# Building the transposed destination one-hot on the vector engine from a broadcast row of window-relative indices, in place of tensor-engine transposes

A Trainium2 kernel in raw Bass, reviewed for correctness before it was run.

## The reference

~~~python
import numpy as np
import jax
import jax.numpy as jnp
def _softmax(x, axis=-1):
    return jax.nn.softmax(x, axis=axis)
def _gelu(x):
    return jax.nn.gelu(x, approximate=True)
def _silu(x):
    return jax.nn.silu(x)
def _sigmoid(x):
    return jax.nn.sigmoid(x)
def _layernorm(x, axis=-1, eps=1e-05):
    m = jnp.mean(x, axis=axis, keepdims=True)
    v = jnp.var(x, axis=axis, keepdims=True)
    return (x - m) / jnp.sqrt(v + eps)
def _scatter_add(tgt, idx, src, axis=0):
    return tgt.at[idx].add(src)
def _segment_sum(src, seg, n):
    return jax.ops.segment_sum(src, seg, n)
kernel_name = 'mk_gnn_resnorm_d2_gnn_r8_65776c'
def setup_inputs(seed: int=0):
    np.random.seed(seed)
    _w = jnp.asarray
    def _rec_inputs():
        import jax
        import jax.numpy as jnp
        _gk = jax.random.key(seed)
        x = -0.0003713 + 1 * jax.random.normal(jax.random.fold_in(_gk, 1), (6250, 128), jnp.float32)
        src = jax.random.randint(jax.random.fold_in(_gk, 2), (100000,), 0, 6250, jnp.int32)
        dst = jnp.minimum((6250 * jax.random.uniform(jax.random.fold_in(_gk, 3), (100000,)) ** 2.0).astype(jnp.int32), 49999)
        _o = jnp.argsort(dst, stable=True)
        src = src[_o]
        dst = dst[_o]
        edge_attr_128 = 2.93046e-05 + 1.00006 * jax.random.normal(jax.random.fold_in(_gk, 11), (100000, 128), jnp.float32)
        edge_attr_16 = 0.000268479 + 0.999861 * jax.random.normal(jax.random.fold_in(_gk, 12), (100000, 16), jnp.float32)
        edge_weight = jax.random.uniform(jax.random.fold_in(_gk, 14), (100000,), jnp.float32, 0.0, 9.99999)
        return (x, src, dst, edge_attr_128, edge_attr_16, edge_weight)
    x, src, dst, edge_attr_128, edge_attr_16, edge_weight = _rec_inputs()
    def _L0_gnn_setup():
        import jax, jax.numpy as jnp
        import numpy as np
        N_NODES = 12500
        N_EDGES = 80000
        HIDDEN = 128
        FILTERS = 128
        RADIAL = 50
        CUTOFF = 10.0
        def _linear_params(key, d_in, d_out):
            kw, kb = jax.random.split(key)
            bound = 1.0 / np.sqrt(d_in)
            W = jax.random.uniform(kw, (d_in, d_out), jnp.float32, -bound, bound)
            b = jax.random.uniform(kb, (d_out,), jnp.float32, -bound, bound)
            return (W, b)
        def _gaussian_smearing(d):
            offsets = jnp.linspace(0.0, CUTOFF, RADIAL, dtype=d.dtype)
            coeff = -0.5 / (offsets[1] - offsets[0]) ** 2
            diff = d[:, None] - offsets[None, :]
            return jnp.exp(coeff * diff * diff)
        key = jax.random.key(seed)
        ks = jax.random.split(key, 12)
        x = jax.random.normal(ks[0], (N_NODES, HIDDEN), jnp.float32)
        edge_index = jax.random.randint(ks[1], (2, N_EDGES), 0, N_NODES, jnp.int64 if jax.config.jax_enable_x64 else jnp.int32)
        edge_attr = jax.random.normal(ks[2], (N_EDGES, 16), jnp.float32)
        distances = jax.random.uniform(ks[3], (N_EDGES,), jnp.float32, 0.0, CUTOFF)
        Wm1, bm1 = _linear_params(ks[4], 2 * HIDDEN + RADIAL, FILTERS)
        Wm2, bm2 = _linear_params(ks[5], FILTERS, FILTERS)
        Wm3, bm3 = _linear_params(ks[6], FILTERS, HIDDEN)
        Wu1, bu1 = _linear_params(ks[7], 2 * HIDDEN, HIDDEN)
        Wu2, bu2 = _linear_params(ks[8], HIDDEN, HIDDEN)
        Wi1, bi1 = _linear_params(ks[9], HIDDEN, HIDDEN)
        Wi2, bi2 = _linear_params(ks[10], HIDDEN, HIDDEN)
        return {'x': x, 'edge_index': edge_index, 'edge_attr': edge_attr, 'distances': distances, 'Wm1': Wm1, 'bm1': bm1, 'Wm2': Wm2, 'bm2': bm2, 'Wm3': Wm3, 'bm3': bm3, 'Wu1': Wu1, 'bu1': bu1, 'Wu2': Wu2, 'bu2': bu2, 'Wi1': Wi1, 'bi1': bi1, 'Wi2': Wi2, 'bi2': bi2}
    _L0_gnn_all = _L0_gnn_setup()
    _L0_gnn_in = {k: v for k, v in _L0_gnn_all.items() if k in ('Wm1', 'bm1', 'Wm2', 'bm2', 'Wm3', 'bm3', 'Wu1', 'bu1', 'Wu2', 'bu2', 'Wi1', 'bi1', 'Wi2', 'bi2')}
    del _L0_gnn_all
    def _L1_gnn_setup():
        import jax, jax.numpy as jnp
        import numpy as np
        C = 1.0
        MIN_NORM = 1e-15
        BALL_EPS = 0.004
        def _norm(v):
            return jnp.maximum(jnp.linalg.norm(v, axis=-1, keepdims=True), MIN_NORM)
        def artanh(y):
            return jnp.arctanh(jnp.clip(y, -1.0 + 1e-07, 1.0 - 1e-07))
        def logmap0(p, c):
            sqrt_c = c ** 0.5
            pn = _norm(p)
            return p / (sqrt_c * pn) * artanh(sqrt_c * pn)
        def expmap0(u, c):
            sqrt_c = c ** 0.5
            un = _norm(u)
            return jnp.tanh(sqrt_c * un) * u / (sqrt_c * un)
        def proj(x, c):
            xn = _norm(x)
            maxnorm = (1.0 - BALL_EPS) / c ** 0.5
            return jnp.where(xn > maxnorm, x / xn * maxnorm, x)
        key = jax.random.key(seed)
        k1, k2, k3, k4 = jax.random.split(key, 4)
        N, E, F = (12500, 80000, 128)
        x = 0.01 * jax.random.normal(k1, (N, F), dtype=jnp.float32)
        adj = jax.random.randint(k2, (2, E), 0, N, dtype=jnp.int64)
        edge_attr = jax.random.normal(k3, (E, F), dtype=jnp.float32)
        att_w = jax.random.normal(k4, (1, 3 * F), dtype=jnp.float32) * (1.0 / np.sqrt(3 * F))
        att_b = jnp.zeros((1,), dtype=jnp.float32)
        return {'x': x, 'adj': adj, 'edge_attr': edge_attr, 'att_w': att_w, 'att_b': att_b}
    _L1_gnn_all = _L1_gnn_setup()
    _L1_gnn_in = {k: v for k, v in _L1_gnn_all.items() if k in ('att_w', 'att_b')}
    del _L1_gnn_all
    return {'x': x, 'src': src, 'dst': dst, 'edge_attr_128': edge_attr_128, 'edge_attr_16': edge_attr_16, 'edge_weight': edge_weight, 'L0_gnn_Wm1': _L0_gnn_in['Wm1'], 'L0_gnn_bm1': _L0_gnn_in['bm1'], 'L0_gnn_Wm2': _L0_gnn_in['Wm2'], 'L0_gnn_bm2': _L0_gnn_in['bm2'], 'L0_gnn_Wm3': _L0_gnn_in['Wm3'], 'L0_gnn_bm3': _L0_gnn_in['bm3'], 'L0_gnn_Wu1': _L0_gnn_in['Wu1'], 'L0_gnn_bu1': _L0_gnn_in['bu1'], 'L0_gnn_Wu2': _L0_gnn_in['Wu2'], 'L0_gnn_bu2': _L0_gnn_in['bu2'], 'L0_gnn_Wi1': _L0_gnn_in['Wi1'], 'L0_gnn_bi1': _L0_gnn_in['bi1'], 'L0_gnn_Wi2': _L0_gnn_in['Wi2'], 'L0_gnn_bi2': _L0_gnn_in['bi2'], 'L1_gnn_att_w': _L1_gnn_in['att_w'], 'L1_gnn_att_b': _L1_gnn_in['att_b']}
def reference(x, src, dst, edge_attr_128, edge_attr_16, edge_weight, L0_gnn_Wm1, L0_gnn_bm1, L0_gnn_Wm2, L0_gnn_bm2, L0_gnn_Wm3, L0_gnn_bm3, L0_gnn_Wu1, L0_gnn_bu1, L0_gnn_Wu2, L0_gnn_bu2, L0_gnn_Wi1, L0_gnn_bi1, L0_gnn_Wi2, L0_gnn_bi2, L1_gnn_att_w, L1_gnn_att_b):
    import jax
    import jax.numpy as jnp
    def _L0_gnn_ref(x, edge_index, edge_attr, distances, Wm1, bm1, Wm2, bm2, Wm3, bm3, Wu1, bu1, Wu2, bu2, Wi1, bi1, Wi2, bi2):
        import jax, jax.numpy as jnp
        import numpy as np
        N_NODES = 12500
        N_EDGES = 80000
        HIDDEN = 128
        FILTERS = 128
        RADIAL = 50
        CUTOFF = 10.0
        def _linear_params(key, d_in, d_out):
            kw, kb = jax.random.split(key)
            bound = 1.0 / np.sqrt(d_in)
            W = jax.random.uniform(kw, (d_in, d_out), jnp.float32, -bound, bound)
            b = jax.random.uniform(kb, (d_out,), jnp.float32, -bound, bound)
            return (W, b)
        def _gaussian_smearing(d):
            offsets = jnp.linspace(0.0, CUTOFF, RADIAL, dtype=d.dtype)
            coeff = -0.5 / (offsets[1] - offsets[0]) ** 2
            diff = d[:, None] - offsets[None, :]
            return jnp.exp(coeff * diff * diff)
        silu = jax.nn.silu
        radial = _gaussian_smearing(distances)
        row, col = (edge_index[0], edge_index[1])
        edge_features = jnp.concatenate([x[row], x[col], radial], axis=-1)
        h = silu(edge_features @ Wm1 + bm1)
        h = silu(h @ Wm2 + bm2)
        messages = h @ Wm3 + bm3
        out = jax.ops.segment_sum(messages, col, num_segments=x.shape[0])
        u = silu(jnp.concatenate([x, out], axis=-1) @ Wu1 + bu1)
        u = u @ Wu2 + bu2
        u = silu(u @ Wi1 + bi1)
        return u @ Wi2 + bi2
    def _L1_gnn_ref(x, adj, edge_attr, att_w, att_b):
        import jax, jax.numpy as jnp
        import numpy as np
        C = 1.0
        MIN_NORM = 1e-15
        BALL_EPS = 0.004
        def _norm(v):
            return jnp.maximum(jnp.linalg.norm(v, axis=-1, keepdims=True), MIN_NORM)
        def artanh(y):
            return jnp.arctanh(jnp.clip(y, -1.0 + 1e-07, 1.0 - 1e-07))
        def logmap0(p, c):
            sqrt_c = c ** 0.5
            pn = _norm(p)
            return p / (sqrt_c * pn) * artanh(sqrt_c * pn)
        def expmap0(u, c):
            sqrt_c = c ** 0.5
            un = _norm(u)
            return jnp.tanh(sqrt_c * un) * u / (sqrt_c * un)
        def proj(x, c):
            xn = _norm(x)
            maxnorm = (1.0 - BALL_EPS) / c ** 0.5
            return jnp.where(xn > maxnorm, x / xn * maxnorm, x)
        N = x.shape[0]
        src, dst = (adj[0], adj[1])
        xt = logmap0(x, C)
        xs = xt[src]
        feats = jnp.concatenate([xs, xt[dst], edge_attr], axis=-1)
        adj_att = jax.nn.sigmoid(feats @ att_w.T + att_b)
        ones = jnp.ones((src.shape[0], 1), dtype=xt.dtype)
        agg_add = jax.ops.segment_sum(xs * adj_att, src, num_segments=N)
        cnt_src = jnp.maximum(jax.ops.segment_sum(ones, src, num_segments=N), 1.0)
        cnt_dst = jnp.maximum(jax.ops.segment_sum(ones, dst, num_segments=N), 1.0)
        mean_src = jax.ops.segment_sum(edge_attr, src, num_segments=N) / cnt_src
        mean_dst = jax.ops.segment_sum(edge_attr, dst, num_segments=N) / cnt_dst
        support_t = xt + agg_add + mean_src + mean_dst
        return proj(expmap0(support_t, C), C)
    edge_index = jnp.stack([src, dst])
    x = _layernorm(x + _L0_gnn_ref(x, edge_index, edge_attr_16, edge_weight, L0_gnn_Wm1, L0_gnn_bm1, L0_gnn_Wm2, L0_gnn_bm2, L0_gnn_Wm3, L0_gnn_bm3, L0_gnn_Wu1, L0_gnn_bu1, L0_gnn_Wu2, L0_gnn_bu2, L0_gnn_Wi1, L0_gnn_bi1, L0_gnn_Wi2, L0_gnn_bi2), axis=-1)
    x = _layernorm(x + _L1_gnn_ref(x, edge_index, edge_attr_128, L1_gnn_att_w, L1_gnn_att_b), axis=-1)
    return x
_drawn_inputs = setup_inputs
def setup_inputs(seed=0):
    import zlib
    import numpy as np
    out = dict(_drawn_inputs(seed))
    spreads = {}
    factors = {'edge_attr_128': 8.0,
     'edge_weight': 64.0,
     'L0_gnn_Wm1': 2.855,
     'L0_gnn_bm1': 25.737,
     'L0_gnn_bm2': 5.577,
     'L0_gnn_bu1': 26.791,
     'L0_gnn_bu2': 7.192,
     'L0_gnn_bi1': 4.473,
     'L1_gnn_att_w': 64.0}
    for name, (base, spread) in spreads.items():
        noise = np.random.default_rng([zlib.crc32(name.encode()), seed]).standard_normal(out[name].shape)
        drawn = base * np.exp(spread * noise) if base else spread * noise
        out[name] = jnp.asarray(drawn.astype(out[name].dtype))
    for name, factor in factors.items():
        out[name] = (out[name] * factor).astype(out[name].dtype)
    return out
~~~

## The kernel before

This version passed the check below.

Parts that the change does not touch are left out, as marked.

~~~python
N, E, H = 6250, 100000, 128
P = 128
NB = 49
NP = NB * P
ME = 512
M = 196
LASTB = E - ME
MASKED = (M * ME - E) // 4
TR = 6400
K = 4
RAD = 50
GRP = 4
W = 128
TOP = NP - W
NE, NGP, NOD, NST = 5, 3, 6, 5
FORCE = None
def edge0(m):
    return min(m * ME, LASTB)
class Plan:
    SEMS = {}
    def __init__(self, nc, ctx, prefix):
        self.nc, self.ctx, self.prefix = nc, ctx, prefix
        self.queues = {k: [] for k in ("pe", "act", "dve", "pool", "sp")}
        self.counts, self.owner = {}, {}
    def op(self, eng, fn, *waits, inc=None, n=1):
        if inc is not None:
            if inc not in self.counts:
                self.SEMS[self.prefix + inc] = self.ctx.enter_context(self.nc.semaphore(self.prefix + inc))
                self.counts[inc], self.owner[inc] = 0, eng
            assert self.owner[inc] == eng, inc
            self.counts[inc] += n
        self.queues[eng].append((fn, [w for w in waits if w is not None], inc, n))
        return self.at(inc) if inc is not None else None
    def at(self, inc):
        return (self.prefix + inc, self.counts[inc]) if inc in self.counts else None
    def run(self, eng, e, seen):
        for fn, waits, inc, n in self.queues[eng]:
# ... lines 38 to 41 left out
            ins = fn()
            if inc is not None:
                ins.then_inc(self.SEMS[self.prefix + inc], n)
def gnn_kernel(nc, A, out):
# ... lines 46 to 49 left out
    ALU, ACT, AX = mybir.AluOpType, mybir.ActivationFunctionType, mybir.AxisListType
    V, S, T, G, SP = nc.vector, nc.scalar, nc.tensor, nc.gpsimd, nc.sync
    COEFF = -0.5 / (10.0 / 49.0) ** 2
    ctx = ExitStack()
    with ctx:
        pc = Plan(nc, ctx, "c_")
        op = pc.op
        def sb(name, shape, dt=f32):
            return ctx.enter_context(nc.sbuf_tensor(name, shape, dt))
        def dr(name, shape, dt=f32):
            return nc.dram_tensor(name, shape, dt, kind="Internal").ap()
        class Region:
            def __init__(self, name, size):
                self.t, self.size, self.off = sb(name, [P, size]), size, 0
            def take(self, shape, dt=f32):
                n = 1
                for k in shape:
                    n *= k
                words = n if dt != bf16 else n // 2
                assert self.off + words <= self.size
                v = self.t[:, self.off:self.off + words]
                self.off += words
                if dt != f32:
                    v = v.bitcast(dt)
                if len(shape) == 2:
                    v = v.rearrange("p (a b) -> p a b", a=shape[0])
                if len(shape) == 3:
                    v = v.rearrange("p (a b c) -> p a b c", a=shape[0], b=shape[1])
                return v
        banks = [ctx.enter_context(nc.psum_tensor(f"bank{i}", [P, 512], f32)) for i in range(8)]
        rx, rt, ra = Region("rx", 6400), Region("rt", NP), Region("ra", 2 * NP)
        x_sb = rx.t[:, 0:NB * H].rearrange("p (b f) -> p b f", b=NB)
        xT = rt.t[:, :]
        acch, acce = ra.t[:, 0:NP], ra.t[:, NP:2 * NP]
        cst = sb("cst", [P, 264])
        ident, iota = cst[:, 0:128], cst[:, 128:256]
        thr, wcol, dummy, noff = (cst[:, 256 + i:257 + i] for i in range(4))
        identb = sb("identb", [P, P], bf16)
        iotab = sb("iotab", [P, P], bf16)
        onesb = sb("onesb", [P, P], bf16)
        zerob = sb("zerob", [P, 160], bf16)
        lo = {k: sb("lo_" + k, [P, 4, M]) for k in "sd"}
        hi = {k: sb("hi_" + k, [P, 4, M]) for k in "sd"}
        mds = sb("mds", [P, 4, M])
        gis = sb("gis", [P, 4, M], i32)
        rel = sb("rel", [P, 4, M])
        ce = sb("ce", [P, 4, M])
        baser = sb("baser", [1, M + 1], i32)
        wm1a = sb("wm1a", [P, 2, H])
        wc = [sb(f"wc{i}", [P, H]) for i in range(2)]
        wm2 = sb("wm2", [P, H])
        wu1 = sb("wu1", [P, 2, H])
# ... lines 102 to 107 left out
        bias3 = sb("bias3", [P, 4, H], bf16)
        bm2r = sb("bm2r", [P, 4, H], bf16)
        attw = sb("attw", [P, 3, H])
        attb = sb("attb", [P, 1])
        acc = sb("acc", [P, 3, NB])
        rcnt = sb("rcnt", [P, 2, NB])
        mv = sb("mv", [P, NB, 2])
        nb = [sb(f"nb{i}", [P, NB]) for i in range(7)]
        ab = [sb(f"ab{i}", [P, NB]) for i in range(2)]
        abp = sb("abp", [P, 2, 3, NB], bf16)
        bt = sb("bt", [P, NB, 4], bf16)
        ring = Region("ring", 17000)
        zerof = ring.t[:, 17000 - H:17000]
        ring.size -= H
        ptab, qtab = dr("ptab", [NP, 3 * H], bf16), dr("qtab", [NP, 3 * H], bf16)
        btab = dr("btab", [NP, 4], bf16)
        tabs = {k: [dr(f"tab_{k}{i}", [TR, H]) for i in range(K)] for k in ("s", "h", "d")}
        rows = ra.take([2, 2, 512], i32)
        rlo, rhi = ra.take([2, 512], i32), ra.take([2, 512], i32)
        rlf, rhf = ra.take([2, 512]), ra.take([2, 512])
        wm3, wu2, wi1 = ra.take([H]), ra.take([H]), ra.take([H])
        wtr = ra.take([2, H])
        bm3r = ra.take([H])
        mn, mx, bs = ra.take([2]), ra.take([2]), ra.take([2])
        bsr = ra.take([2, P])
        ones1 = ra.take([1])
        brow, bres, bpart = ra.take([4, H])[0:1], ra.take([2, 4 * H])[0:1], ra.take([3, 4 * H], bf16)[0:1]
        assert ra.off <= 2 * NP
        stg = [ring.take([2, 2, 3 * H], bf16) for _ in range(NST)]
        stf = [ring.take([2, 256]) for _ in range(NST)]
        ring.off = 0
        def load(dst, src, eng="sp", name="ld"):
            e = {"sp": SP, "act": S}[eng]
            return op(eng, lambda: e.dma_start(dst, src), inc=f"{name}_{eng}", n=16)
        z0 = op("dve", lambda: V.memset(zerof, 0.0), inc="z0")
        zr = op("dve", lambda: V.memset(rows[64:128, :, 1, :], 0), inc="zr")
        for t, v in ((wc[0][:, :], 0.0), (wc[1][:, :], 0.0), (bias3[:, :, :], 0.0), (bm2r[:, :, :], 0.0), (zerob[:, :], 0.0),
                     (onesb[:, :], 1.0), (ones1, 1.0), (bt[:, :, :], 0.0)):
            z1 = op("dve", lambda t=t, v=v: V.memset(t, v), inc="z0")
        for j, nm in enumerate(("bm1", "bm2", "bu1", "bi2")):
            load(brow[0:1, j, :], A["L0_gnn_" + nm].rearrange("(o f) -> o f", o=1), name="brow")
        load(cst[:, :], A["consts"], "act", "cst")
        for u, name in enumerate(("src", "dst")):
            a = A[name]
            for r, (e0, n, p0, j) in enumerate(((0, P, 0, 0), (P * ME, 67, 0, 1), (LASTB, 1, 67, 1))):
                op("sp", lambda a=a, u=u, e0=e0, n=n, p0=p0, j=j: SP.dma_start(
                    rows[p0:p0 + n, u, j, :], a[e0:e0 + n * ME].rearrange("(m e) -> m e", e=ME)), zr, inc="ri" + name, n=16)
        full = NB - 1
        zx = op("dve", lambda: V.memset(x_sb[96:128, full, :], 0.0), inc="z0")
        for b0 in range(0, full, 12):
            op("act", lambda b0=b0: S.dma_start(x_sb[:, b0:b0 + 12, :],
                                                A["x"][b0 * P:(b0 + 12) * P, :].rearrange("(b p) f -> p b f", p=P)),
               inc="lx", n=16)
        op("act", lambda: S.dma_start(x_sb[0:N - full * P, full, :], A["x"][full * P:N, :]), zx, inc="lx", n=16)
        load(wm1a[:, :, :], A["L0_gnn_Wm1"][0:256, :].rearrange("(a p) f -> p a f", p=P))
        load(wm3, A["L0_gnn_Wm3"])
# ... lines 164 to 169 left out
        load(wi2[:, :], A["L0_gnn_Wi2"])
        load(attw[:, :, :].rearrange("p a f -> p (a f)"), A["L1_gnn_att_w"].to_broadcast([P, 3 * H]))
        load(attb[:, :], A["L1_gnn_att_b"].rearrange("(o f) -> o f", o=1).to_broadcast([P, 1]))
        for i in range(2):
            op("sp", lambda i=i: SP.dma_start(wc[i][64 * i:64 * i + RAD, :], A["L0_gnn_Wm1"][256:256 + RAD, :]), z1,
               inc="ld_sp", n=16)
        wld, cld = pc.at("ld_sp"), pc.at("cst_act")
        def table_zeros(k):
            def piece(i, j):
# ... lines 179 to 183 left out
        c0 = op("dve", lambda: V.tensor_copy(iotab[:, :], iota), inc="c0")
        cur, t = brow.rearrange("o a f -> o (a f)"), None
        for k in range(3):
            c1 = op("dve", lambda k=k, cur=cur: V.tensor_copy(bpart[0:1, k, :], cur), t, pc.at("brow_sp"), inc="c1")
            if k < 2:
                nxt = bres[0:1, k, :]
                t = op("dve", lambda k=k, cur=cur, nxt=nxt: V.tensor_tensor(nxt, cur, bpart[0:1, k, :], ALU.subtract), c1,
                       inc="c1")
                cur = nxt
        for k in range(3):
            b3 = op("sp", lambda k=k: SP.dma_start(bias3[k:k + 1, :, :].rearrange("o a f -> o (a f)"), bpart[0:1, k, :]),
                    c1, z1, inc="b3", n=16)
        tcp = {}
        nt = 0
        for u, (k, name) in enumerate((("s", "src"), ("d", "dst"))):
            ri = pc.at("ri" + name)
            r = rows[:, u]
            op("dve", lambda r=r: V.tensor_single_scalar(rlo, r, 127, ALU.bitwise_and), ri, tcp.get("cv"), inc="r0")
            d0 = op("dve", lambda r=r: V.tensor_single_scalar(rhi, r, 7, ALU.logical_shift_right), inc="r0")
            op("dve", lambda: V.tensor_copy(rlf, rlo), d0, tcp.get("pe"), inc="r0")
            d0 = tcp["cv"] = op("dve", lambda: V.tensor_copy(rhf, rhi), inc="r0")
            for j, (n, m0) in enumerate(((P, 0), (M - P, P))):
                for srcr, dstc in ((rlf, lo[k]), (rhf, hi[k])):
                    bk = banks[1 + nt % 4]
                    for s in range(4):
                        v = srcr[0:n, j, :].rearrange("m (e s) -> m s e", s=4)[:, s, :]
                        t = op("pe", lambda v=v, bk=bk, s=s, n=n: T.transpose(bk[:, s * P:s * P + n], v, ident[0:n, 0:n]),
                               d0, cld, tcp.get(nt - 4), inc="rt")
                    tcp[nt] = op("dve", lambda bk=bk, dstc=dstc, n=n, m0=m0: V.tensor_copy(
                        dstc[:, :, m0:m0 + n], bk[:, :].rearrange("p (s m) -> p s m", s=4)[:, :, 0:n]), t, inc="r1")
                    nt += 1
            tcp["pe"] = t
        cols0 = pc.at("r1")
        w = op("dve", lambda: V.scalar_tensor_tensor(out=mds[:, :, :], in0=hi["s"][:, :, :], scalar=128.0,
                                                     in1=lo["s"][:, :, :], op0=ALU.mult, op1=ALU.add), cols0, inc="r2")
        w2 = op("dve", lambda: V.scalar_tensor_tensor(out=rel[:, :, :], in0=hi["d"][:, :, :], scalar=128.0,
                                                      in1=lo["d"][:, :, :], op0=ALU.mult, op1=ALU.add), inc="r2")
        w = op("dve", lambda: V.tensor_copy(gis[:, :, :], mds[:, :, :]), w, inc="r2")
        w = op("dve", lambda: V.tensor_scalar(mds[:, :, :], mds[:, :, :], dummy, None, ALU.subtract), w, inc="r2")
        op("dve", lambda: V.memset(mds[0:MASKED, :, M - 1], 0.0), w, inc="r2")
        for t in (lo["s"], hi["s"], lo["d"], hi["d"]):
            cols = op("dve", lambda t=t: V.memset(t[0:MASKED, :, M - 1], -1.0), w2, inc="r2")
        op("dve", lambda: V.tensor_reduce(mn, rows[:, 1], AX.X, ALU.min), pc.at("ridst"), inc="r3")
        d = op("dve", lambda: V.tensor_reduce(mx, rows[:, 1], AX.X, ALU.max), inc="r3")
        d = op("dve", lambda: V.tensor_scalar(bs, mn, float(TOP), None, ALU.min), d, inc="r3")
        op("dve", lambda: V.tensor_copy(bsr, bs.rearrange("p (a o) -> p a o", o=1).to_broadcast([P, 2, P])), d, inc="r3")
        d = op("dve", lambda: V.tensor_tensor(mx, mx, bs, ALU.subtract), d, inc="r3")
        d = op("dve", lambda: V.tensor_scalar(mx, mx, float(W - 1), None, ALU.is_gt), d, inc="r3")
        for j, n in ((0, P), (1, M - P)):
            op("pe", lambda j=j, n=n: T.matmul(banks[5][:, j * P:j * P + n], bsr[:, j, :], ident[:, 0:n], start=(j == 0),
                                               stop=True, skip_group_check=True), d, cld, inc="rb")
            op("pe", lambda j=j, n=n: T.matmul(banks[6][0:1, j * P:j * P + n], bs[:, j:j + 1], ident[:, 0:n], start=(j == 0),
                                               stop=True, skip_group_check=True), inc="rb")
        for j in range(2):
            t = op("pe", lambda j=j: T.matmul(banks[6][0:1, 256:257], mx[:, j:j + 1], ones1, start=False, stop=(j == 1),
                                              skip_group_check=True), z1, inc="rb")
        d = op("dve", lambda: V.tensor_tensor(rel[:, :, :], rel[:, :, :], banks[5][:, 0:M].rearrange(
            "p (o m) -> p o m", o=1).to_broadcast([P, 4, M]), ALU.subtract), t, w2, inc="r3")
        relr = op("dve", lambda: V.memset(rel[0:MASKED, :, M - 1], -1.0), d, inc="r3")
        op("dve", lambda: V.tensor_copy(baser[0:1, 0:M], banks[6][0:1, 0:M]), inc="r3")
        flag = op("dve", lambda: V.tensor_scalar(baser[0:1, M:M + 1], banks[6][0:1, 256:257], 0.0, None, ALU.is_equal),
                  inc="r3")
        for s in range(4):
            c2 = op("dve", lambda s=s: V.tensor_copy(bm2r[0:3, s, :], bias3[0:3, 1, :]), b3, inc="c2")
        br = op("dve", lambda: V.tensor_copy(bm3r, bcol[:, 0:1].to_broadcast([P, H])), inc="c2")
        for j, w in enumerate((wm3, wu2)):
            t = op("pe", lambda j=j, w=w: T.transpose(banks[7][:, j * P:(j + 1) * P], w, ident), wld, inc="wt")
        d = op("dve", lambda: V.tensor_copy(wtr, banks[7][:, 0:256].rearrange("p (a f) -> p a f", a=2)), t, inc="c3")
        op("pe", lambda: T.matmul(banks[7][:, 0:128], wtr[:, 0, :], wu1[:, 1, :], start=True, stop=True), d, inc="wt")
# ... lines 253 to 260 left out
        for q in range(13):
            nq = min(4, NB - 4 * q)
            bk = banks[1 + q % 2]
            for i in range(nq):
                t = op("pe", lambda q=q, i=i, bk=bk: T.transpose(bk[:, i * P:(i + 1) * P], x_sb[:, 4 * q + i, :], ident),
                       pc.at("lx"), zx, cols0, fr.get(("x", q - 2)), inc="xt")
            fr["x", q] = op("act", lambda q=q, nq=nq, bk=bk: S.copy(xT[:, 4 * q * P:(4 * q + nq) * P], bk[:, 0:nq * P]), t,
                            inc="xtc")
        def table_sums(q):
# ... lines 270 to 353 left out
        def radial_load(pl, g, wb, free):
            h = GRP // 2
            for half in range(2):
                for c in range(h):
                    e0 = edge0(g * GRP + half * h + c)
                    t = pl.op("sp", lambda half=half, c=c, e0=e0: SP.dma_start(
                        wb[64 * half:64 * half + 64, c, :],
                        A["edge_weight"][e0:e0 + ME].rearrange("(o e) -> o e", o=1).to_broadcast([64, ME])), free,
                        inc=f"wb{g % 2}", n=16)
            return t
        def radial_square(pl, wb, loaded):
            return pl.op("act", lambda: S.activation(wb, wb, ACT.Square, bias=noff), loaded, inc="rsq")
        def radial(pl, wb, rd, a, free):
            return pl.op("act", lambda: S.activation(rd.rearrange("p c (s e) -> p c e s", s=4),
                                                     wb.rearrange("p c (e s) -> p c e s", s=4), ACT.Exp, scale=COEFF), a, free,
                         inc="rex")
        pf = Plan(nc, ctx, "f_")
        fo = pf.op
        rx.off = rt.off = ra.off = ring.off = 0
        gp = [rx.take([4, 3 * H], bf16) for _ in range(NGP)]
        rad = [rx.take([2, ME]) for _ in range(2)]
        wbc = [rx.take([2, ME]) for _ in range(2)]
        qw = [ring.take([3 * H], bf16) for _ in range(3)]
        ea = [ring.take([4, H + 1]) for _ in range(NE)]
# ... lines 378 to 380 left out
        ohh = [ring.take([4, P], bf16) for _ in range(4)]
        ohtd = [ring.take([4, P], bf16) for _ in range(3)]
        ohts = [ring.take([8, P], bf16) for _ in range(2)]
        ohlf = [ring.take([4, P]) for _ in range(2)]
        sel = [ring.take([4, P]) for _ in range(2)]
        idf = ring.take([4])
        idx = [ring.take([4], i32) for _ in range(3)]
        mk = ring.take([4, 52])
        oha = [ring.take([4, NB]) for _ in range(2)]
        lg, at = [ring.take([4]) for _ in range(2)], [ring.take([4]) for _ in range(2)]
        bwin = [ring.take([4], bf16) for _ in range(3)]
        at0 = ring.off
        h1 = [ring.take([ME]) for _ in range(2)]
        val = [ring.take([4, H]) for _ in range(2)]
        ring.off = at0
        nu, nt_, nz, nr = [[ring.take([2, H]) for _ in range(2)] for _ in range(4)]
        assert ring.off == at0 + 2048
        rs = [ring.take([4, H + 1]) for _ in range(3)]
        tch = [ra.t[:, i * 2048:(i + 1) * 2048].rearrange("p (k b f) -> p k b f", k=K, b=4) for i in range(3)]
        sup = xT.rearrange("p (b f) -> p b f", b=NB)
        TN = M + 6
        N5 = TN + 29
        PLAIN = N5 + 17 + 3 - M
        items = [("A", m) for m in range(M)] + [("B", m) for m in range(PLAIN)]
        late = 0
        for m in range(PLAIN, M):
            items.append(("BA", m))
            while late * (M - PLAIN) < PLAIN * (m - PLAIN + 1):
                items.append(("T", late))
                late += 1
        k = {}
        free = {}
        for v in ea:
            wready5 = fo("dve", lambda v=v: V.tensor_copy(v[:, :, H:H + 1], wcol.rearrange(
                "p (o b) -> p o b", o=1).to_broadcast([P, 4, 1])), *start, *tabdone, inc="wv")
        zeroing = table_zeros("s")
        def base(e, m):
            return e.value_load(baser[0:1, m:m + 1], min_val=0, max_val=TOP)
        z = fo("pool", lambda: G.memset(ra.t[:, :], 0.0), b3, *start, inc="zacc")
        for r in range(4):
            fo("dve", lambda r=r: V.memset(ohh[r], 0.0), *start, *tabdone, inc="zh")
            zh = pf.at("zh")
            k["ohh", r - 4] = fo("dve", lambda r=r: V.memset(ohh[r][:, :, NB:NB + 3], 1.0), zh, inc="zh")
        def prefetch(i):
            if i >= len(items) or items[i][0] == "T":
                return
            m = items[i][1]
            e0, v = edge0(m), ea[i % NE]
            k["ea", i] = fo("sp", lambda: SP.dma_start(
                v[:, :, 0:H], A["edge_attr_128"][e0:e0 + ME, :].rearrange("(p s) f -> p s f", s=4)), *tabdone,
                *k.get(("eafree", i - NE), ()), inc=f"ea{i % NE}", n=16)
        def gather(i):
            if i >= len(items) or items[i][0] != "A":
                return
            m, v, q = items[i][1], gp[i % NGP], qw[i % 3]
            k["qw", i] = fo("sp", lambda: SP.dma_start(q, qtab[bass.ds(base(SP, m), W), :]), *tabdone,
                            k.get(("h1p", i - 3)), inc=f"qw{i % 3}", n=16)
            for s in range(4):
                k["gp", i] = fo("pool", lambda s=s: G.indirect_dma_start(
                    out=v[:, s, :], out_offset=None, in_=ptab[:, :],
                    in_offset=bass.IndirectOffsetOnAxis(ap=gis[:, s, m:m + 1], axis=0)),
                    cols, *tabdone, pc.at("xt"), k.get(("h1p", i - NGP)), inc=f"gp{i % NGP}", n=16)
        def s0(i):
            kind, m = items[i]
            src = "d" if kind == "A" else "s"
            if kind == "A":
                v = ea[i % NE]
                k["dot"] = fo("dve", lambda: V.tensor_tensor(prod, v[:, :, 0:H], attw[:, 2:3, :].to_broadcast([P, 4, H]), ALU.mult),
                              k["ea", i], k.get("ce"), inc="dot")
                k["eafree", i] = [k["dot"]]
            elif kind in ("BA", "T"):
                q = bwin[i % 3]
                k["bw", i] = fo("sp", lambda: SP.dma_start(q, btab[bass.ds(base(SP, m), W), :]), k["btab"],
                                k.get(("gat", i - 3)), inc=f"bw{i % 3}", n=16)
            o, l, h = ohd[i % NOD], ohl[i % 4], ohh[i % 4]
            for s in range(4):
                fo("dve", lambda s=s: V.tensor_scalar(l[:, s, :], iotab[:, :], lo[src][:, s, m:m + 1], None, ALU.is_equal),
                   *k.get(("olfree", i - 4), ()), inc="ol")
            k["oh", i] = fo("dve", lambda: V.tensor_tensor(
                h[:, :, 0:NB], iota[:, 0:NB].rearrange("p (o b) -> p o b", o=1).to_broadcast([P, 4, NB]),
                hi[src][:, :, m:m + 1].to_broadcast([P, 4, NB]), ALU.is_equal), k.get(("ohh", i - 4)),
                *k.get(("ohhfree", i - 4), ()), inc="ol")
            for s in range(4):
                k["od", i] = fo("dve", lambda s=s: V.tensor_scalar(o[:, s, :], iota, rel[:, s, m:m + 1], None, ALU.is_equal),
                                k.get(("odfree", i - NOD)), *start, inc="od")
            if kind == "A":
                k["ce"] = fo("dve", lambda: V.tensor_reduce(ce[:, :, m], prod, AX.X, ALU.add), k["dot"], inc="ce")
        def s1(i):
            kind, m = items[i]
            o, l, h = ohd[i % NOD], ohl[i % 4], ohh[i % 4]
            if kind != "A":
                bk = banks[1][:, :].bitcast(bf16).rearrange("p (a e) -> p a e", a=8)
                n = 4 if kind == "T" else 8
                for s in range(n):
                    w = l[:, s, :] if s < 4 else h[:, s - 4, :]
                    p = fo("pe", lambda s=s, w=w: T.transpose(bk[:, s, :], w, identb[:, :]), k["oh", i], free.get(1), inc="ots")
                ot = ohts[i % 2]
                free[1] = k["ots", i] = fo("act", lambda: S.copy(ot[:, 0:n, :], bk[:, 0:n, :]), p, k.get(("otsfree", i - 2)),
                                           inc="otsc")
            if kind != "B":
                for s in range(4):
                    p2 = fo("pe", lambda s=s: T.transpose(banks[3][:, s * P:(s + 1) * P], o[:, s, :], ident), k["od", i],
                            free.get(3), inc="otd")
                k["odfree", i] = p2
                od = ohtd[i % 3]
                free[3] = k["otd", i] = fo("act", lambda: S.copy(od.rearrange("p s e -> p (s e)"), banks[3][:, :]), p2,
                                           k.get(("otdfree", i - 3)), inc="otdc")
            if kind != "T":
                bank, c0_ = (banks[7], 0) if kind == "A" else (banks[0], 0)
                for s in range(4):
                    p = fo("pe", lambda s=s: T.matmul(bank[:, c0_:c0_ + NB], l[:, s, :], h[:, s, 0:NB], start=False, stop=False,
                                                      skip_group_check=True), k["oh", i], inc="cnt")
            k["olfree", i] = [p]
            k["ohhfree", i] = [p]
        def s3c(i):
            if items[i][0] in ("BA", "T"):
                f, l = ohlf[i % 2], ohl[i % 4]
                k["olf", i] = fo("act", lambda: S.copy(f, l), k["oh", i], k.get(("smm", i - 2)), inc="olf")
                k["olfree", i] = k["olfree", i] + [k["olf", i]]
        def s2(i):
            kind, m = items[i]
            if kind == "A":
                g, od, q, hh = gp[i % NGP], ohtd[i % 3], qw[i % 3], h1[i % 2]
                bi = (1, 5)[i % 2]
                bk = banks[bi]
                half, c = divmod(m % GRP, GRP // 2)
                rd = rad[(m // GRP) % 2]
                fo("pe", lambda: T.matmul(bk[:, :], wc[half][:, :], rd[:, c, :], start=True, stop=False,
                                          skip_group_check=True), k["rad", m // GRP], free.get(bi), inc="h1p")
                for u in range(3):
                    k["otdfree", i] = fo("pe", lambda u=u: T.matmul(
                        bk[:, :], q[:, u * H:(u + 1) * H], od.rearrange("p s e -> p (s e)"), start=False, stop=False,
                        skip_group_check=True), k["otd", i], k["qw", i], inc="h1p")
                for s in range(4):
                    for u in range(3):
# ... lines 516 to 518 left out
                k["h1p", i] = k["radused", m // GRP] = p
                free[bi] = k["h1", i] = fo("act", lambda: S.activation(hh, bk[:, :], ACT.Silu), p, k.get(("h2p", i - 2)),
                                          inc="h1")
                return
            ot, od, h = ohts[i % 2], ohtd[i % 3], ohh[i % 4]
            if kind != "T":
                sl = sel[i % 2]
                for s in range(4):
# ... lines 527 to 531 left out
                k["otsfree", i] = p
                free[2] = k["sel", i] = fo("act", lambda: S.activation(sl.rearrange("p s e -> p (s e)"), banks[2][:, :],
                                                                       ACT.Relu, bias=neg4[:, :]), p, k.get(("rp", i - 2)),
                                           neg4z, inc="sel")
# ... lines 536 to 696 left out
        def nodes(t):
            if t == TN:
                k["cntd"] = fo("dve", lambda: V.tensor_copy(acc[:, 1, :], banks[7][:, 0:NB]), pf.at("cnt"), inc="cntd")
                free[7] = k["cntd"]
                for b0 in range(0, full, 12):
                    fo("sp", lambda b0=b0: SP.dma_start(x_sb[:, b0:b0 + 12, :], A["x"][b0 * P:(b0 + 12) * P, :].rearrange(
                        "(b p) f -> p b f", p=P)), k["h1p", M - 1], k["rad", M // GRP - 1], inc="x", n=16)
                zz = fo("dve", lambda: V.memset(x_sb[96:128, full, :], 0.0), k["h1p", M - 1], k["rad", M // GRP - 1],
                        inc="cntd")
                k["x"] = fo("sp", lambda: SP.dma_start(x_sb[0:N - full * P, full, :], A["x"][full * P:N, :]), zz, inc="x",
                            n=16)
            for c, f in ((3, n3), (2, n2), (1, n1), (0, n0)):
# ... lines 709 to 715 left out
            if t == N5 + 17:
                log_scale(fdv, fac)
                d = k["abp"] = fdv(lambda: V.tensor_copy(bt[:, :, 0:3], abp[:, 1, :, :].rearrange("p k b -> p b k")))
                k["btab"] = fo("sp", lambda: SP.dma_start(btab.rearrange("(b p) c -> p b c", p=P), bt[:, :, :]), d, inc="bt",
                               n=16)
        def radials(t):
            g, r = divmod(t + 6, GRP)
            if r == 0 and 0 <= g < M // GRP:
                k["wb", g] = radial_load(pf, g, wbc[g % 2], k.get(("rad", g - 2)) or pc.at("xt"))
            g, r = divmod(t + 2, GRP)
            if r == 0 and 0 <= g < M // GRP:
# ... lines 727 to 732 left out
        neg4z = fo("dve", lambda: V.memset(neg4[:, :], -4.0), inc="neg4")
        ni = len(items)
        ATT, ROW, ALL = ("BA", "T"), ("B", "BA"), ("A", "B", "BA", "T")
        STAGES = ((6, ("A",), s4), (3, ATT, s3c), (0, ALL, s0), (6, ("A",), s4b), (3, ROW, s3), (4, ATT, s4s), (5, ("A",), s3), (3, ATT, s2b),
                  (3, ("A",), s2), (2, ("B", "BA", "T"), s2), (1, ALL, s1))
        for t in range(-6, ni + 7):
            for c, kinds, f in STAGES:
                if 0 <= t - c < ni and items[t - c][0] in kinds:
                    f(t - c)
            nodes(t)
            radials(t)
            if 8 <= t < 8 + 4 * len(zeroing) and t % 4 == 0:
                k["tz"] = zeroing[(t - 8) // 4](pf)
            if t + 1 >= 0:
                prefetch(t + 1)
            if t >= 0:
                gather(t)
        dv, ac, rstd = fdv, fac, frstd
        state["dv"] = pf.at("acce")
        dv(lambda: V.tensor_copy(acc[:, 0, :], banks[0][:, 0:NB]), pf.at("cnt"), pf.at("smm"), k.get("idx"), k.get("mkr"))
        dv(lambda: V.tensor_scalar(rcnt[:, :, :], acc[:, 0:2, :], 1.0, None, ALU.max))
        dv(lambda: V.reciprocal(rcnt[:, :, :], rcnt[:, :, :]))
        dv(lambda: V.tensor_scalar(acc[:, 2, :], banks[0][:, 98:147], 1.0, None, ALU.add))
        dv(lambda: V.tensor_tensor(nb[3][:, :], nb[3][:, :], acc[:, 2, :], ALU.mult))
        ready = state["dv"]
        sq = None
        sdone = [k["sc", M - 1, s] for s in range(4)]
        for q in range(13):
            n = min(4, NB - 4 * q)
            tc_ = tch[q % 3]
            for i in range(K):
                tt = fo("sp", lambda i=i, q=q, n=n, tc_=tc_: SP.dma_start(
                    tc_[:, i, 0:n, :], tabs["s"][i][4 * q * P:(4 * q + n) * P, :].rearrange("(b p) f -> p b f", p=P)),
                    *sdone, ready, k.get(("tc", q - 3)), inc=f"tc{q % 3}", n=16)
            bk, bd = banks[1 + q % 2], banks[5 + q % 2]
            for u in range(n):
                p2 = fo("pe", lambda u=u, q=q, bd=bd: T.transpose(bd[:, u * P:(u + 1) * P], acce[:, (4 * q + u) * P:
                                                                  (4 * q + u + 1) * P], ident), ready, k.get(("fm", q - 2)),
                        free.get(5), free.get(6), inc="fd")
            for i in range(K):
                p = fo("pe", lambda i=i, n=n, tc_=tc_, bk=bk: T.matmul(bk[:, 0:n * P], ident, tc_[:, i, 0:n, :], start=(i == 0),
                                                                       stop=(i == K - 1)), tt, k.get(("fs", q - 2)), free.get(1),
                       free.get(2), inc="fs")
            k["tc", q] = p
            for u in range(n):
                b = 4 * q + u
                d = fo("dve", lambda u=u, b=b, bd=bd: V.tensor_scalar(sup[:, b, :], bd[:, u * P:(u + 1) * P],
                                                                      rcnt[:, 1, b:b + 1], None, ALU.mult), p2, inc="f1")
            k["fm", q] = d
            for u in range(n):
# ... lines 783 to 791 left out
            for u in range(n):
                b = 4 * q + u
                sq = fo("act", lambda b=b: S.activation(prod[:, 1, :], sup[:, b, :], ACT.Square, accum_out=nb[1][:, b:b + 1]),
                        e2, sq, inc="fq")
        state["dv"] = e2
# ... lines 797 to 810 left out
        for q in range(13):
# ... lines 812 to 816 left out
            if q < 12:
                o = fo("sp", lambda q=q: SP.dma_start(out[4 * q * P:(4 * q + 4) * P, :].rearrange("(b p) f -> p b f", p=P),
                                                      x_sb[:, 4 * q:4 * q + 4, :]), d, inc="out", n=16)
            else:
                o = fo("sp", lambda: SP.dma_start(out[full * P:N, :], x_sb[0:N - full * P, full, :]), d, inc="out", n=16)
        fo("sp", lambda: SP.nop(), o)
        pg = Plan(nc, ctx, "g_")
        pg.op("sp", lambda: SP.nop())
        block = ctx.enter_context(nc.Block())
        def body(name, e):
            seen = {}
            pc.run(name, e, seen)
            e.wait_ge(Plan.SEMS[flag[0]], flag[1])
            ok = e.value_load(baser[0:1, M:M + 1], min_val=0, max_val=1)
# ... lines 831 to 835 left out
        def _(e):
            body("sp", e)
        @block.gpsimd
        def _(e):
            body("pool", e)
        @block.scalar
        def _(e):
            body("act", e)
        @block.vector
        def _(e):
            body("dve", e)
        @block.tensor
        def _(e):
            body("pe", e)
_INS = ['x', 'src', 'dst', 'edge_attr_128', 'edge_weight', 'L0_gnn_Wm1', 'L0_gnn_bm1', 'L0_gnn_Wm2', 'L0_gnn_bm2',
        'L0_gnn_Wm3', 'L0_gnn_bm3', 'L0_gnn_Wu1', 'L0_gnn_bu1', 'L0_gnn_Wu2', 'L0_gnn_bu2', 'L0_gnn_Wi1', 'L0_gnn_bi1',
        'L0_gnn_Wi2', 'L0_gnn_bi2', 'L1_gnn_att_w', 'L1_gnn_att_b']
def consts():
    import numpy as np
    c = np.zeros((128, 264), np.float32)
    p = np.arange(128)
    c[:, 0:128] = np.eye(128)
    c[:, 128:256] = p[None, :]
    c[:, 256] = 1.25 * 2.0 ** (64 - p)
    c[:, 257] = 2.0 ** (63 - p)
    c[:, 258] = 6250 + p
    off = np.linspace(0.0, 10.0, 50).astype(np.float32)
    c[0:50, 259] = -off
    c[64:114, 259] = -off
    return c
def kernel(**inputs):
    import numpy as _np
    import concourse.bacc as _bacc
    from concourse import mybir as _mybir
    from concourse.bass_utils import run_bass_kernel_spmd as _run
    nc = _bacc.Bacc("TRN2", target_bir_lowering=False, num_devices=1)
    arrays, args = {}, {}
    for name in _INS + ["consts"]:
        a = consts() if name == "consts" else _np.ascontiguousarray(inputs[name])
        arrays[f"in_{name}"] = a
        args[name] = nc.dram_tensor(f"in_{name}", a.shape, _mybir.dt.from_np(a.dtype), kind="ExternalInput").ap()
    out = nc.dram_tensor("out_0", (6250, 128), _mybir.dt.float32, kind="ExternalOutput").ap()
    gnn_kernel(nc, args, out)
    r = _run(nc, [arrays], core_ids=[0])
    return r.results[0]["out_0"]
~~~

## The change

The kernel needs, for each block of 512 edges, a one-hot with window nodes on partitions and edges along the free axis. It used to build the edge-major one-hot, transpose it four times into PSUM and copy it out on the scalar engine. The new version writes the relative destination indices once to a DRAM table `reld`. It then broadcasts one row per block to all partitions and gets the transposed one-hot with a single `is_equal` against a partition-number column, which frees the tensor engine, the scalar engine and PSUM bank 3 of that work. The broadcast rows borrow `ohlf` in the message phase and `h1` in the attention phase, when those buffers are idle.

~~~diff
--- before.py
+++ after.py
@@ -82,9 +82,9 @@
         xT = rt.t[:, :]
         acch, acce = ra.t[:, 0:NP], ra.t[:, NP:2 * NP]
         cst = sb("cst", [P, 264])
         ident, iota = cst[:, 0:128], cst[:, 128:256]
-        thr, wcol, dummy, noff = (cst[:, 256 + i:257 + i] for i in range(4))
+        thr, wcol, dummy, noff, pcol = (cst[:, 256 + i:257 + i] for i in range(5))
         identb = sb("identb", [P, P], bf16)
         iotab = sb("iotab", [P, P], bf16)
         onesb = sb("onesb", [P, P], bf16)
         zerob = sb("zerob", [P, 160], bf16)
@@ -119,16 +119,18 @@
         ring = Region("ring", 17000)
         zerof = ring.t[:, 17000 - H:17000]
         ring.size -= H
         ptab, qtab = dr("ptab", [NP, 3 * H], bf16), dr("qtab", [NP, 3 * H], bf16)
+        reld = dr("reld", [2 * P, ME], bf16)
         btab = dr("btab", [NP, 4], bf16)
         tabs = {k: [dr(f"tab_{k}{i}", [TR, H]) for i in range(K)] for k in ("s", "h", "d")}
         rows = ra.take([2, 2, 512], i32)
         rlo, rhi = ra.take([2, 512], i32), ra.take([2, 512], i32)
         rlf, rhf = ra.take([2, 512]), ra.take([2, 512])
         wm3, wu2, wi1 = ra.take([H]), ra.take([H]), ra.take([H])
         wtr = ra.take([2, H])
         bm3r = ra.take([H])
+        relrow = ra.take([2, ME], bf16)
         mn, mx, bs = ra.take([2]), ra.take([2]), ra.take([2])
         bsr = ra.take([2, P])
         ones1 = ra.take([1])
         brow, bres, bpart = ra.take([4, H])[0:1], ra.take([2, 4 * H])[0:1], ra.take([3, 4 * H], bf16)[0:1]
@@ -226,9 +228,16 @@
         op("dve", lambda: V.tensor_reduce(mn, rows[:, 1], AX.X, ALU.min), pc.at("ridst"), inc="r3")
         d = op("dve", lambda: V.tensor_reduce(mx, rows[:, 1], AX.X, ALU.max), inc="r3")
         d = op("dve", lambda: V.tensor_scalar(bs, mn, float(TOP), None, ALU.min), d, inc="r3")
         op("dve", lambda: V.tensor_copy(bsr, bs.rearrange("p (a o) -> p a o", o=1).to_broadcast([P, 2, P])), d, inc="r3")
+        for j in range(2):
+            rr = op("dve", lambda j=j: V.tensor_scalar(
+                relrow[:, j, :].rearrange("m (s e) -> m e s", s=4), rows[:, 1, j, :].rearrange("m (e s) -> m e s", s=4),
+                bs[:, j:j + 1], None, ALU.subtract), d, inc="r4")
         d = op("dve", lambda: V.tensor_tensor(mx, mx, bs, ALU.subtract), d, inc="r3")
+        for j, n in ((0, P), (1, M - P)):
+            op("sp", lambda j=j, n=n: SP.dma_start(reld[j * P:j * P + n, :], relrow[0:n, j, :]), rr, inc="rd", n=16)
+        reldone = [pc.at("rd")]
         d = op("dve", lambda: V.tensor_scalar(mx, mx, float(W - 1), None, ALU.is_gt), d, inc="r3")
         for j, n in ((0, P), (1, M - P)):
             op("pe", lambda j=j, n=n: T.matmul(banks[5][:, j * P:j * P + n], bsr[:, j, :], ident[:, 0:n], start=(j == 0),
                                                stop=True, skip_group_check=True), d, cld, inc="rb")
@@ -395,8 +404,10 @@
         ring.off = at0
         nu, nt_, nz, nr = [[ring.take([2, H]) for _ in range(2)] for _ in range(4)]
         assert ring.off == at0 + 2048
         rs = [ring.take([4, H + 1]) for _ in range(3)]
+        rb = [ohlf[u // 2].rearrange("p s e -> p (s e)")[:, (u % 2) * 256:(u % 2 + 1) * 256].bitcast(bf16) for u in range(3)]
+        rbl = [h1[u // 2][:, (u % 2) * 256:(u % 2 + 1) * 256].bitcast(bf16) for u in range(3)]
         tch = [ra.t[:, i * 2048:(i + 1) * 2048].rearrange("p (k b f) -> p k b f", k=K, b=4) for i in range(3)]
         sup = xT.rearrange("p (b f) -> p b f", b=NB)
         TN = M + 6
         N5 = TN + 29
@@ -428,8 +439,15 @@
             e0, v = edge0(m), ea[i % NE]
             k["ea", i] = fo("sp", lambda: SP.dma_start(
                 v[:, :, 0:H], A["edge_attr_128"][e0:e0 + ME, :].rearrange("(p s) f -> p s f", s=4)), *tabdone,
                 *k.get(("eafree", i - NE), ()), inc=f"ea{i % NE}", n=16)
+        def place(i):
+            if i >= len(items) or items[i][0] == "B":
+                return
+            kind, m = items[i]
+            r = (rb if kind == "A" else rbl)[i % 3]
+            k["rb", i] = fo("sp", lambda: SP.dma_start(r, reld[m:m + 1, :].to_broadcast([P, ME])), *reldone,
+                            k.get(("otd", i - 3)), *tabdone, k.get("abp"), inc=f"rb{i % 3}", n=16)
         def gather(i):
             if i >= len(items) or items[i][0] != "A":
                 return
             m, v, q = items[i][1], gp[i % NGP], qw[i % 3]
@@ -459,9 +477,9 @@
             k["oh", i] = fo("dve", lambda: V.tensor_tensor(
                 h[:, :, 0:NB], iota[:, 0:NB].rearrange("p (o b) -> p o b", o=1).to_broadcast([P, 4, NB]),
                 hi[src][:, :, m:m + 1].to_broadcast([P, 4, NB]), ALU.is_equal), k.get(("ohh", i - 4)),
                 *k.get(("ohhfree", i - 4), ()), inc="ol")
-            for s in range(4):
+            for s in range(4 if kind != "T" else 0):
                 k["od", i] = fo("dve", lambda s=s: V.tensor_scalar(o[:, s, :], iota, rel[:, s, m:m + 1], None, ALU.is_equal),
                                 k.get(("odfree", i - NOD)), *start, inc="od")
             if kind == "A":
                 k["ce"] = fo("dve", lambda: V.tensor_reduce(ce[:, :, m], prod, AX.X, ALU.add), k["dot"], inc="ce")
@@ -477,15 +495,11 @@
                 ot = ohts[i % 2]
                 free[1] = k["ots", i] = fo("act", lambda: S.copy(ot[:, 0:n, :], bk[:, 0:n, :]), p, k.get(("otsfree", i - 2)),
                                            inc="otsc")
             if kind != "B":
-                for s in range(4):
-                    p2 = fo("pe", lambda s=s: T.transpose(banks[3][:, s * P:(s + 1) * P], o[:, s, :], ident), k["od", i],
-                            free.get(3), inc="otd")
-                k["odfree", i] = p2
-                od = ohtd[i % 3]
-                free[3] = k["otd", i] = fo("act", lambda: S.copy(od.rearrange("p s e -> p (s e)"), banks[3][:, :]), p2,
-                                           k.get(("otdfree", i - 3)), inc="otdc")
+                od, r = ohtd[i % 3].rearrange("p s e -> p (s e)"), (rb if kind == "A" else rbl)[i % 3]
+                k["otd", i] = fo("dve", lambda: V.tensor_scalar(od, r, pcol, None, ALU.is_equal), k["rb", i],
+                                 k.get(("otdfree", i - 3)), inc="otdc")
             if kind != "T":
                 bank, c0_ = (banks[7], 0) if kind == "A" else (banks[0], 0)
                 for s in range(4):
                     p = fo("pe", lambda s=s: T.matmul(bank[:, c0_:c0_ + NB], l[:, s, :], h[:, s, 0:NB], start=False, stop=False,
@@ -744,8 +758,9 @@
             if 8 <= t < 8 + 4 * len(zeroing) and t % 4 == 0:
                 k["tz"] = zeroing[(t - 8) // 4](pf)
             if t + 1 >= 0:
                 prefetch(t + 1)
+                place(t + 1)
             if t >= 0:
                 gather(t)
         dv, ac, rstd = fdv, fac, frstd
         state["dv"] = pf.at("acce")
@@ -859,8 +874,9 @@
     c[:, 256] = 1.25 * 2.0 ** (64 - p)
     c[:, 257] = 2.0 ** (63 - p)
     c[:, 258] = 6250 + p
     off = np.linspace(0.0, 10.0, 50).astype(np.float32)
+    c[:, 260] = p
     c[0:50, 259] = -off
     c[64:114, 259] = -off
     return c
 def kernel(**inputs):
~~~

## The check

The check is the build for the chip, then a run in the instruction-level simulator with its race detector on. The run must end, and the outputs must be finite and agree with the reference within bounds. The ways it can end:

A. it passes
B. a data race: two accesses to the same memory (SBUF, PSUM or DRAM) that nothing orders, a PSUM bank conflict among them
C. a semaphore race: a wait that different increments can meet, or an increment or clear that is not ordered with a wait and can change what the wait sees
D. deadlock or hang: instructions wait on each other for ever, whether the build finds the cycle, the simulator stops, or the run times out
E. NaN or inf turns up in an output or on the way
F. wrong values: finite, but they differ from the reference by more than the check allows
G. a read of memory that was never written or still holds another tile's data, or an access out of bounds
H. the build refuses the kernel: no space, an operand or instruction that the hardware rules do not allow, or a check of the builder such as low-precision accumulation
I. the chip stops the program with an error

## The review, before the run

**Setup of `reld`.** `relrow` takes 512 words of `ra`. The running total ends at 9991 of 12544 words, so the region assert holds. `rr` waits for the op that writes `bs`, and all of `rows[:, 1]` has been loaded or zeroed. Output `m (s e) -> m e s` against input `m (e s) -> m e s` puts edge 4e+s at column s*128+e, the order the old bank-3 copy gave. Rows 0..127 and 128..195 are written, and partition 67 of j=1 is the last block. Both DMAs wait `rr`, and `reldone` is the full count of 32.

**Reuse of `ra` (least trusted).** `relrow` lies at words 6912..7424 of `ra`, and the two `rd` DMAs read it asynchronously. The main phase clears all of `ra` on GpSimd: `z = fo("pool", lambda: G.memset(ra.t[:, :], 0.0), b3, *start, inc="zacc")`.

- That wait list names `b3`, the earlier DMA that reads `bpart` out of `ra`. It does not name `rd`.
- `reldone` is waited on only in `place`, by the SP queue. Nothing shown carries it to the pool queue, and no setup compute op waits on `rd`.
- `b3` is issued before `rd` on SP, so it proves nothing about `rd`. Even a later SP DMA on fewer engines would not: the Trainium skill's DMA page says completion is not FIFO per issuing engine.
- `start` is in omitted, unchanged lines. Naming `b3` beside it suggests it does not list every setup semaphore.

In real time the reads finish long before the memset, so values should be right. A happens-before detector would still see a DMA read and an engine write that nothing orders.

**Row buffers.** `place(i)` waits `otd(i-3)`, already emitted because s1 runs at delay 1. The DVE compare waits `rb(i)`. Each `rb{i%3}` semaphore has one DMA in flight.

- `rb` in `ohlf`: s3c's first write waits `k["oh", i]`, which follows every A-phase compare on DVE.
- `rbl` in `h1`: the first BA item is index 251 and its `place` runs at t=250. `abp` is set at t=248 and waited on. The last node group leaves n3 at TN+27=229, and its chain feeds `abp`.

**One-hot `o`.** s1 no longer sets `odfree`.

- B items never transposed `o` but still built it, so a later stage must read it and free it. A and BA presumably do the same.
- T items no longer write `o`. When item i-6 is T, the wait vanishes. DVE has by then waited on `olfree(i-4)`, which is later on PE than the old reader.
- PE lost its s1 wait on `k["od", i]`. In s2 it waits on `otd(i)`, which follows `od(i)` on DVE.

**Slot `ohtd`.** The writer is now DVE. It waits `otdfree(i-3)`, and PE readers wait `k["otd", i]`. `otdc` has one owner in the shown code.

**Masked edges.** `reld` carries real indices for the 352 repeated edges of block 195, where `rel` holds -1. In A the scatter still uses the masked `o`. In BA the source one-hot is zero because `lo["s"]` is -1. Finite values are multiplied by zero, so sums do not change.

**Numerics and types.** Relative indices 0..127 are exact in bf16, and the `flag` test bounds the window. `pcol` is fp32 column 260 of a 264-column constant. DMA broadcast from DRAM and bf16 views of fp32 storage are both already in use.

**Deadlock.** Every visible new wait names an op emitted earlier, so emission order is a valid schedule for it.

Chances: A 31%, B 56%, C 2%, D 2%, E 1%, F 3%, G 2%, H 3%, I 0%.

Forecast: B

## The result

The version failed with a data race.

~~~text
RaceCondition: Single-core race (core 0)
WRITE(ra) without proper synchronization with prior op READ(ra) that updates c_rd to 16, but this WRITE only waited on c_rd >= 0. The prior op is SDMA packets on HWDGE queue of SP (qSPDynamicHW) engines 0,1,2,3,4,5,6,7,8,9,10,11,12,13,14,15 (#27 on engine 0).
Prior Instruction I-83 :  SP DMACopy wait:S[c_r4]>=2 out=[dt.bfloat16@reld_set:[[512, 128], [1, 512]]] in=[dt.bfloat16@ra_set+13824:[[25088, 128], [1, 512]]] queue=qSPDynamicHW mode=Copy oob_is_err=True cce_op=AluOpType.bypass single_packet=False ant_dge_precooked=True  update:S[c_rd]+=16
Current Instruction I-7950 :  PL Memset wait:S[c_ld_sp]>=224 out=[dt.float32@ra_set:[[12544, 128], [1, 12544]]] mode=Const constant=0  update:S[f_zacc]++1
~~~

## The repair

A later version passed the same check. Against the failing version:

~~~diff
--- before.py
+++ after.py
@@ -421,19 +421,19 @@
                 late += 1
         k = {}
         free = {}
         for v in ea:
             wready5 = fo("dve", lambda v=v: V.tensor_copy(v[:, :, H:H + 1], wcol.rearrange(
                 "p (o b) -> p o b", o=1).to_broadcast([P, 4, 1])), *start, *tabdone, inc="wv")
         zeroing = table_zeros("s")
         def base(e, m):
             return e.value_load(baser[0:1, m:m + 1], min_val=0, max_val=TOP)
-        z = fo("pool", lambda: G.memset(ra.t[:, :], 0.0), b3, *start, inc="zacc")
+        z = fo("pool", lambda: G.memset(ra.t[:, :], 0.0), b3, *reldone, *start, inc="zacc")
         for r in range(4):
             fo("dve", lambda r=r: V.memset(ohh[r], 0.0), *start, *tabdone, inc="zh")
             zh = pf.at("zh")
             k["ohh", r - 4] = fo("dve", lambda r=r: V.memset(ohh[r][:, :, NB:NB + 3], 1.0), zh, inc="zh")
         def prefetch(i):
             if i >= len(items) or items[i][0] == "T":
                 return
             m = items[i][1]
             e0, v = edge0(m), ea[i % NE]
~~~

## Why

**The fault.** The change puts a new tenant, `relrow`, into the region `ra` and adds two DMAs that read it. It gives the later clear of `ra` no wait on them.

`relrow = ra.take([2, ME], bf16)` comes after 2048 words of `rows`, four takes of 1024, three of 128 (`wm3, wu2, wi1`), 256 (`wtr`) and 128 (`bm3r`). It therefore starts at word 6912 and occupies 512 words. In bf16 elements the start is 13824, which is the `ra_set+13824` in the tool's message.

**Order of events.**

1. Two DVE ops fill `relrow` and raise `c_r4` to 2.
2. SP then issues two DMAs, `SP.dma_start(reld[j * P:j * P + n, :], relrow[0:n, j, :])`, each adding 16 to `c_rd`. I-83 is the first of them: it waits on `c_r4>=2` and moves 128 rows of 512 elements.
3. The main phase issues `z = fo("pool", lambda: G.memset(ra.t[:, :], 0.0), b3, *start, inc="zacc")`. This is I-7950, which writes all 12544 words of every partition, `relrow` among them.

The memset's list holds `b3` and `start`. `b3` covers the DMAs that read `bpart`, an older tenant of `ra`. The lines that build `start` are left out, but the report settles what they contribute: the write "only waited on c_rd >= 0". Neither a direct wait nor a chain through another semaphore orders it after I-83.

The changed lines do define `reldone = [pc.at("rd")]`, which stands for `c_rd` at 32. They wait on it only in `place`, whose DMAs sit on the SP queue. That protects the reads of `reld` in DRAM. It says nothing to the pool queue, which overwrites the source in SBUF.

**The repair.** One line changes: `*reldone` joins the memset's waits. The target of 32 is the sum of both DMAs, so once the wait passes both reads of `relrow` have finished. The report names only the first DMA; the wait covers the second as well.

This cures the fault. It adds the missing order between the read and the write, and the race goes away for that reason. It cannot close a cycle: the two DMAs wait only on `c_r4`, which setup ops on DVE raise, and nothing in the setup depends on the memset. Every other line of the repair's diff is context, and the repaired version passed.

That pass also bears on the rest of the change, which the repair left alone. The borrowed `rb` and `rbl` buffers, the dropped one-hots of the T items and the compare against `pcol` all survived the same check.

**Not settled.** The evidence does not show whether the memset ever overlapped the DMA in simulated time, or whether the values would have come out right. The check stopped at the race.

## On a chip

The order is missing on a chip too: the skill pages say engines synchronise only through semaphores and that only a DMA's full count shows it is done, so a late read could copy zeros into `reld`, which would give a wrong one-hot and finite wrong sums. The instruction ids give no times: each engine's body is built separately, so the gap from I-83 to I-7950 does not say how likely such a late read is, and nothing shown measures it.

## The review in hindsight

The review was right, in both place and letter. The deciding step was to read the memset's wait list against the new reader: "That wait list names `b3`, the earlier DMA that reads `bpart` out of `ra`. It does not name `rd`." It then checked where `reldone` is used, found only the SP queue, and refused to let `b3` stand in for a later DMA. Its word range, 6912 to 7424, agrees with the offset in the report.

One sentence went further than the evidence: "In real time the reads finish long before the memset, so values should be right." No line shown times the two, and the run stopped before any values were compared.

## What to carry to other kernels

When a change places a new buffer in a region that is later cleared or carved up again as a whole, list every wait on that clear and look for the completion of each reader of the new buffer, DMA reads included. A wait on a DMA's result, placed where the destination is consumed, does not by itself protect the source from another engine. A neighbouring tenant's semaphore in the wait list is a sign that the order of every other tenant needs checking too, and an earlier DMA on the same queue does not vouch for a later one.
